# A change to a kernel

A Trainium2 kernel in raw Bass. Each change is traced through the code before it is run; then its result is given, and at the end why.

## The inputs

From the reference program:

~~~python
kernel_name = 'mk_dlrm_tower_d1_rec_r8_8725f2'
~~~

The reference program's inputs, by name, type and shape:

~~~text
dense_ctx: float32 [1024, 16]
ids: int32 [1024, 32]
tbl_0: float32 [1250, 16]
tbl_1: float32 [1000, 16]
tbl_2: float32 [1000, 16]
tbl_3: float32 [1000, 16]
tbl_4: float32 [125000, 16]
tbl_5: float32 [1250, 16]
tbl_6: float32 [12500, 16]
tbl_7: float32 [1000, 16]
tbl_8: float32 [1000, 16]
tbl_9: float32 [12500, 16]
tbl_10: float32 [1000, 16]
tbl_11: float32 [12500, 16]
tbl_12: float32 [12500, 16]
tbl_13: float32 [12500, 16]
tbl_14: float32 [1000, 16]
tbl_15: float32 [1250, 16]
tbl_16: float32 [1000, 16]
tbl_17: float32 [125000, 16]
tbl_18: float32 [1250, 16]
tbl_19: float32 [1000, 16]
tbl_20: float32 [12500, 16]
tbl_21: float32 [12500, 16]
tbl_22: float32 [12500, 16]
tbl_23: float32 [1250, 16]
tbl_24: float32 [125000, 16]
tbl_25: float32 [1000, 16]
tbl_26: float32 [125000, 16]
tbl_27: float32 [1000, 16]
tbl_28: float32 [12500, 16]
tbl_29: float32 [125000, 16]
tbl_30: float32 [1250, 16]
tbl_31: float32 [1000, 16]
W_top1: float32 [208, 512]
b_top1: float32 [512]
W_top2: float32 [512, 256]
b_top2: float32 [256]
W_top3: float32 [256, 1]
L0_rec_W0: float32 [32, 32, 64]
L0_rec_W1: float32 [32, 64, 64]
L0_rec_W2: float32 [32, 64, 64]
~~~

## The kernel

This version passes the check below.

~~~python
from contextlib import ExitStack
import numpy as np
import concourse.bass as bass
from concourse import mybir
F32 = mybir.dt.float32
I32 = mybir.dt.int32
U32 = mybir.dt.uint32
ALU = mybir.AluOpType
ACT = mybir.ActivationFunctionType
AX_X = mybir.AxisListType.X
P = 128
FIELDS = 32
DIM = 16
BATCH = 1024
MAPS = 64
SAMPLES = 64
COLS = SAMPLES * DIM
HALF = 512
SH = SAMPLES // 2
STREAMS = BATCH // SAMPLES
TB = 2 * SAMPLES
TILES = BATCH // TB
GROUPS = P // FIELDS
GATHERS = SAMPLES // GROUPS
ROWS = 2 * FIELDS
NCH = FIELDS * MAPS // P
BASES = [1, 5, 9, 13, 0, 2, 3, 4, 6, 7, 8, 10, 11, 12, 14, 15]
L0CH = 4
H1, H2 = 512, 256
DENSE = 16
ZD_ROWS = MAPS + DENSE
Y_ROW = 96
ZD_BUFS = 3
ZG_BUFS = 4
DMA_RING = 8192
ORDER = [(0, 0), (0, 1), (1, 0), (0, 2), (1, 1), (1, 2)]
for _t in range(1, TILES):
    ORDER += [(2 * _t + s, layer) for layer in range(3) for s in range(2)]
POOL_CHUNKS = {(0, 0): 0, (1, 0): 0, (0, 1): 4, (1, 1): 2, (0, 2): 4, (1, 2): 2}
POOL_CHUNKS_FIRST = {(0, 0): 0, (1, 0): 0, (0, 1): 0, (1, 1): 4, (0, 2): 0, (1, 2): 4}
GATHERS_BEFORE = 8
GATHERS_AFTER = [1, 1, 1, 1, 4, 4, 1, 1, 1, 1, 4, 4]
GATHERS_FIRST = 64
GATHERS_AFTER_FIRST = [2] * 8
class Plan:
    def __init__(self):
        self.dve, self.pool, self.merged = [], [], []
        nd = ng = 0
        for stream, layer in ORDER:
            n = L0CH if layer == 0 else NCH
            split = n - (POOL_CHUNKS if stream > 1 else POOL_CHUNKS_FIRST)[stream % 2, layer]
            dve = [("dve", nd + i, j, min(2, split - j)) for i, j in enumerate(range(0, split, 2))]
            pool = [("pool", ng + i, j, 1) for i, j in enumerate(range(split, n))]
            merged, taken = [], 0
            for i, item in enumerate(dve):
                merged.append(item)
                while taken < len(pool) and (taken + 1) * len(dve) <= (i + 1) * (len(pool) + 1):
                    merged.append(pool[taken])
                    taken += 1
            self.dve.append(dve)
            self.pool.append(pool)
            self.merged.append(merged + pool[taken:])
            nd += len(dve)
            ng += len(pool)
PLAN = Plan()
def phase_of(stream, layer):
    return ORDER.index((stream, layer))
def before_in_slot(q):
    same = [x for x in range(q) if ORDER[x][0] % 2 == ORDER[q][0] % 2]
    return same[-1] if same else None
def evacuations(q):
    return sum(layer < 2 for _, layer in ORDER[:q + 1])
def build_cin_tower(nc, ids, dense_t, tables, w0a, w0b, w12, wtop1, btop1, wtop2, btop2, wtop3, eye, out):
    with ExitStack() as ctx:
        def sb(name, shape, dt=F32):
            return ctx.enter_context(nc.sbuf_tensor(name, shape, dt))
        def psum(name, shape):
            return ctx.enter_context(nc.psum_tensor(name, shape, F32))
        def sem(name):
            return ctx.enter_context(nc.semaphore(name))
        rolled = sb("rolled", [P, 2, NCH, COLS])
        zd = sb("zd", [P, ZD_BUFS, 2, COLS])
        zg = sb("zg", [P, ZG_BUFS, COLS])
        xk_sb = sb("xk_sb", [P, 2, COLS])
        base = sb("base", [P, COLS])
        relu_ab = sb("relu_ab", [P, 2, HALF])
        emb = sb("emb", [P, 2, GATHERS * DIM])
        ids_sb = sb("ids_sb", [P, 1 + STREAMS * GATHERS], I32)
        index = sb("index", [P, STREAMS * GATHERS], I32)
        w0 = sb("w0", [P, L0CH + 1, MAPS])
        w12_sb = sb("w12_sb", [P, 2, NCH, MAPS])
        wt1a = sb("wt1a", [P, H1])
        wt1b = sb("wt1b", [ZD_ROWS, H1])
        wt2 = sb("wt2", [P, H1 // P, H2])
        wt3 = sb("wt3", [P, H2 // P])
        bt1 = sb("bt1", [P, H1 // P])
        bt2 = sb("bt2", [P, H2 // P])
        eye_sb = sb("eye_sb", [P, P])
        zpart = sb("zpart", [P, 2, 3, 2, SH])
        z01 = sb("z01", [P, TB])
        z2d_y = sb("z2d_y", [P, BATCH])
        h1 = sb("h1", [P, H1 // P, TB])
        h2 = sb("h2", [P, H2 // P, TB])
        z2d, y_sb = z2d_y[0:ZD_ROWS, :], z2d_y[Y_ROW:Y_ROW + 1, :]
        w0rev = zg[:, 0, 0:L0CH * MAPS].rearrange("p (j k) -> p j k", k=MAPS)
        acc = psum("acc", [P, 2, HALF])
        xk_ps = psum("xk_ps", [P, 2, COLS])
        stage = psum("stage", [P, HALF])
        mlp = psum("mlp", [P, HALF])
        scratch = nc.dram_tensor("x0_scratch", [STREAMS, ROWS, COLS], F32, kind="Internal").ap()
        first_ids_in = sem("first_ids_in")
        later_ids_in = sem("later_ids_in")
        first_index = sem("first_index")
        later_index = sem("later_index")
        w0_in = sem("w0_in")
        w0_ready = sem("w0_ready")
        const_in = sem("const_in")
        const_count = 16 * 10
        gathered = [sem("gathered_a"), sem("gathered_b")]
        scratch_in = [sem("scratch_a_in"), sem("scratch_b_in")]
        base_in = sem("base_in")
        rolled_in = [[sem(f"rolled_{'ab'[s]}{j}_in") for j in range(NCH)] for s in range(2)]
        base_ps = sem("base_ps")
        squares_ready = sem("squares_ready")
        zd_ready = sem("zd_ready")
        zd_used = sem("zd_used")
        zg_ready = sem("zg_ready")
        zg_used = sem("zg_used")
        xk_ps_ready = sem("xk_ps_ready")
        xk_sb_ready = sem("xk_sb_ready")
        relu_ready = sem("relu_ready")
        reduced = sem("reduced")
        zsum_done = sem("zsum_done")
        zsum_sb = sem("zsum_sb")
        h1_done = sem("h1_done")
        h1_sb = sem("h1_sb")
        h2_done = sem("h2_done")
        h2_sb = sem("h2_sb")
        y_done = sem("y_done")
        y_ready = sem("y_ready")
        last_z01_done = sem("last_z01_done")
        last_z01_sb = sem("last_z01_sb")
        last_z2_done = sem("last_z2_done")
        last_z2_sb = sem("last_z2_sb")
        last_h1_done = sem("last_h1_done")
        last_h1_sb = sem("last_h1_sb")
        last_h2_done = sem("last_h2_done")
        last_h2_sb = sem("last_h2_sb")
        out_done = sem("out_done")
        block = ctx.enter_context(nc.Block())
        def repeated(x, w):
            return bass.AP(x.tensor, x.offset, [x.ap[0], [0, w], x.ap[-1]])
        def by_half(x):
            return x.rearrange("p (s h b) -> p s h b", s=2, h=2)
        last_h1_bank = [xk_ps[:, 0, 0:TB], xk_ps[:, 0, HALF:HALF + TB], stage[:, 0:TB], acc[:, 0, 0:TB]]
        last_h2_bank = [mlp[:, 0:TB], acc[:, 1, 0:TB]]
        last_y_bank = xk_ps[0:1, 0, 0:TB]
        @block.sync
        def _(sp):
            def store_scratch(i):
                sp.wait_ge(gathered[i % 2], 16 * GATHERS * (i // 2 + 1))
                for copy in range(2):
                    sp.dma_start(scratch[i, copy * FIELDS:(copy + 1) * FIELDS, :].rearrange(
                        "f (g c) -> (f g) c", g=GROUPS), emb[:, i % 2, :]).then_inc(scratch_in[i % 2], 16)
            def rows_from(first, i, step):
                return bass.AP(scratch.tensor, scratch.offset + (i * ROWS + first) * COLS,
                               [[COLS, FIELDS], [step * COLS, GROUPS], [1, COLS]])
            def load_stream(i):
                s = i % 2
                sp.wait_ge(scratch_in[s], 32 * (i // 2 + 1))
                if i > 0:
                    sp.wait_ge(base_ps, 2 * i)
                    sp.wait_ge(squares_ready, i)
                sp.dma_start(base[:, :], rows_from(0, i, 0)).then_inc(base_in, 16)
                order = PLAN.merged[phase_of(i - 2, 2) if i > 1 else phase_of(i, 1)]
                for who, n, first, w in order:
                    if i > 1:
                        sp.wait_ge(zd_ready if who == "dve" else zg_ready, n + 1)
                    for j in range(first, first + w):
                        sp.dma_start(rolled[:, s, j, :], rows_from(BASES[j], i, 1)).then_inc(rolled_in[s][j], 16)
            sp.dma_start(ids_sb[:, 0:1 + GATHERS], ids[:, 0:1 + GATHERS]).then_inc(first_ids_in, 16)
            sp.dma_start(ids_sb[:, 1 + GATHERS:], ids[:, 1 + GATHERS:]).then_inc(later_ids_in, 16)
            sp.dma_start(w0[:, :, :], w0a).then_inc(w0_in, 16)
            sp.dma_start(w0rev, w0b).then_inc(w0_in, 16)
            sp.dma_start(w12_sb[:, 0, :, :], w12[0]).then_inc(const_in, 16)
            sp.dma_start(w12_sb[:, 1, :, :], w12[1]).then_inc(const_in, 16)
            sp.dma_start(eye_sb[:, :], eye).then_inc(const_in, 16)
            sp.dma_start(wt1a[:, :], wtop1[0:P, :]).then_inc(const_in, 16)
            sp.dma_start(wt1b[:, :], wtop1[P:P + ZD_ROWS, :]).then_inc(const_in, 16)
            sp.dma_start(wt2[:, :, :], wtop2.rearrange("(c p) n -> p c n", p=P)).then_inc(const_in, 16)
            sp.dma_start(wt3[:, :], wtop3).then_inc(const_in, 16)
            sp.dma_start(bt1[:, :], btop1).then_inc(const_in, 16)
            sp.dma_start(bt2[:, :], btop2).then_inc(const_in, 16)
            sp.dma_start(z2d[MAPS:ZD_ROWS, :], dense_t).then_inc(const_in, 16)
            store_scratch(0)
            load_stream(0)
            store_scratch(1)
            load_stream(1)
            for t in range(1, TILES):
                store_scratch(2 * t)
                store_scratch(2 * t + 1)
                load_stream(2 * t)
                load_stream(2 * t + 1)
            sp.wait_ge(y_ready, TILES)
            sp.dma_start(out.rearrange("b o -> o b"), y_sb[:, :]).then_inc(out_done, 16)
            sp.wait_ge(out_done, 16)
        @block.gpsimd
        def _(pool):
            def gather(g):
                i, c = g // GATHERS, g % GATHERS
                if c == 0:
                    if i == 1:
                        pool.wait_ge(later_index, 1)
                    if i > 1:
                        pool.wait_ge(scratch_in[i % 2], 32 * (i // 2))
                pool.indirect_dma_start(emb[:, i % 2, c * DIM:(c + 1) * DIM], None, tables,
                                        bass.IndirectOffsetOnAxis(index[:, g:g + 1].bitcast(U32), 0)
                                        ).then_inc(gathered[i % 2], 16)
            def product(q, n, j):
                stream, layer = ORDER[q]
                s = stream % 2
                if n >= ZG_BUFS:
                    pool.wait_ge(zg_used, n - ZG_BUFS + 1)
                if layer == 1:
                    pool.wait_ge(rolled_in[s][j], 16 * (stream // 2 + 1))
                nc.gpsimd.tensor_tensor(zg[:, n % ZG_BUFS, :], rolled[:, s, j, :], xk_sb[:, s, :],
                                        ALU.mult).then_inc(zg_ready, 1)
            total = STREAMS * GATHERS
            pool.wait_ge(first_index, 1)
            done = 0
            for t in range(TILES):
                for g in range(done, min(total, done + (GATHERS_BEFORE if t else GATHERS_FIRST))):
                    gather(g)
                    done = g + 1
                after = iter(GATHERS_AFTER if t else GATHERS_AFTER_FIRST)
                for q in range(6 * t, 6 * t + 6):
                    if PLAN.pool[q]:
                        pool.wait_ge(xk_sb_ready, 4 * evacuations(before_in_slot(q)))
                    for _, n, j, _ in PLAN.pool[q]:
                        product(q, n, j)
                        for g in range(done, min(total, done + next(after))):
                            gather(g)
                            done = g + 1
        @block.vector
        def _(dve):
            dve.wait_ge(first_ids_in, 16)
            nc.vector.tensor_tensor(index[:, 0:GATHERS], ids_sb[:, 1:1 + GATHERS],
                                    ids_sb[:, 0:1].to_broadcast([P, GATHERS]), ALU.add).then_inc(first_index, 1)
            dve.wait_ge(later_ids_in, 16)
            nc.vector.tensor_tensor(index[:, GATHERS:], ids_sb[:, 1 + GATHERS:],
                                    ids_sb[:, 0:1].to_broadcast([P, (STREAMS - 1) * GATHERS]),
                                    ALU.add).then_inc(later_index, 1)
            dve.wait_ge(w0_in, 32)
            nc.vector.tensor_tensor(w0[:, 0:L0CH, :], w0[:, 0:L0CH, :], w0rev,
                                    ALU.add).then_inc(w0_ready, 1)
            def reduce_d(q):
                stream, layer = ORDER[q]
                s, t = stream % 2, stream // 2
                if layer == 0 and s == 0 and t > 1:
                    dve.wait_ge(zsum_done, t - 1)
                dve.wait_ge(relu_ready, q + 1)
                nc.vector.tensor_reduce(zpart[:, t % 2, layer, s, :],
                                        relu_ab[:, s, :].rearrange("p (b d) -> p b d", d=DIM),
                                        AX_X, ALU.add).then_inc(reduced, 1)
            sums_first = {(1, 3): 0, (3, 1): 1, (3, 4): 2, (4, 4): 3, (5, 4): 4}
            sums_after = {(1, 1): -1, (2, 2): 0, (2, 5): 1, (3, 4): 2, (4, 4): 3, (5, 4): 4}
            for t in range(TILES):
                for k in range(6):
                    q = 6 * t + k
                    stream, layer = ORDER[q]
                    s = stream % 2
                    if layer == 0:
                        dve.wait_ge(base_ps, 2 * (stream + 1))
                    else:
                        dve.wait_ge(xk_ps_ready, 4 * evacuations(before_in_slot(q)))
                    for x, (_, n, j, w) in enumerate(PLAN.dve[q]):
                        if n >= ZD_BUFS:
                            dve.wait_ge(zd_used, n - ZD_BUFS + 1)
                        for c in range(j, j + w):
                            if layer == 0 or (layer == 1 and c >= L0CH):
                                dve.wait_ge(rolled_in[s][c], 16 * (stream // 2 + 1))
                        nc.vector.tensor_tensor(zd[:, n % ZD_BUFS, 0:w, :], rolled[:, s, j:j + w, :],
                                                repeated(xk_ps[:, s, :], w), ALU.mult).then_inc(zd_ready, 1)
                        which = (sums_first if t == 0 else sums_after).get((k, x))
                        if which is not None:
                            reduce_d(6 * t + which)
            reduce_d(6 * TILES - 1)
        @block.scalar
        def _(act):
            def base_to_ps(i):
                s = i % 2
                act.wait_ge(base_in, 16 * (i + 1))
                for h in range(2):
                    nc.scalar.copy(xk_ps[:, s, h * HALF:(h + 1) * HALF],
                                   base[:, h * HALF:(h + 1) * HALF]).then_inc(base_ps, 1)
                nc.scalar.activation(xk_sb[:, s, :], base[:, :], ACT.Square).then_inc(squares_ready, 1)
            def evacuate(q):
                stream, layer = ORDER[q]
                s = stream % 2
                who, n, _, _ = PLAN.merged[q][-1]
                act.wait_ge(zd_used if who == "dve" else zg_used, n + 1)
                if layer < 2:
                    for dst, ready in ((xk_ps, xk_ps_ready), (xk_sb, xk_sb_ready)):
                        for h in range(2):
                            for copy in range(2):
                                nc.scalar.activation(
                                    dst[copy * MAPS:(copy + 1) * MAPS, s, h * HALF:(h + 1) * HALF],
                                    acc[h * MAPS:(h + 1) * MAPS, s, :], ACT.Relu).then_inc(ready, 1)
                before = before_in_slot(q)
                if before is not None:
                    act.wait_ge(reduced, before + 1)
                nc.scalar.activation(relu_ab[:, s, :], acc[:, s, :], ACT.Relu).then_inc(relu_ready, 1)
            def zsum_to_sb(m):
                act.wait_ge(zsum_done, m + 1)
                nc.scalar.copy(z01[:, :], mlp[:, 0:TB]).then_inc(zsum_sb, 1)
                nc.scalar.copy(z2d[0:MAPS, m * TB:(m + 1) * TB], mlp[0:MAPS, TB:2 * TB]).then_inc(zsum_sb, 1)
            def h1_to_sb(m):
                act.wait_ge(h1_done, m + 1)
                for c in range(H1 // P):
                    nc.scalar.activation(h1[:, c, :], mlp[:, c * TB:(c + 1) * TB], ACT.Relu,
                                         bias=bt1[:, c:c + 1]).then_inc(h1_sb, 1)
            def h2_to_sb(m):
                act.wait_ge(h2_done, m + 1)
                for c in range(H2 // P):
                    nc.scalar.activation(h2[:, c, :], mlp[:, c * TB:(c + 1) * TB], ACT.Relu,
                                         bias=bt2[:, c:c + 1]).then_inc(h2_sb, 1)
            def y_to_sb(m):
                act.wait_ge(y_done, m + 1)
                nc.scalar.copy(y_sb[:, m * TB:(m + 1) * TB], mlp[0:1, 0:TB]).then_inc(y_ready, 1)
            base_to_ps(0)
            evacuate(0)
            base_to_ps(1)
            evacuate(1)
            evacuate(2)
            evacuate(3)
            base_to_ps(2)
            evacuate(4)
            evacuate(5)
            base_to_ps(3)
            act.wait_ge(const_in, const_count)
            for t in range(1, TILES):
                last = t == TILES - 1
                q = 6 * t
                evacuate(q)
                evacuate(q + 1)
                zsum_to_sb(t - 1)
                evacuate(q + 2)
                h1_to_sb(t - 1)
                evacuate(q + 3)
                h2_to_sb(t - 1)
                evacuate(q + 4)
                if not last:
                    base_to_ps(2 * t + 2)
                y_to_sb(t - 1)
                if last:
                    act.wait_ge(last_z01_done, 1)
                    nc.scalar.copy(z01[:, :], stage[:, 0:TB]).then_inc(last_z01_sb, 1)
                evacuate(q + 5)
                if not last:
                    base_to_ps(2 * t + 3)
            m = TILES - 1
            act.wait_ge(last_z2_done, 1)
            nc.scalar.copy(z2d[0:MAPS, m * TB:], mlp[0:MAPS, TB:2 * TB]).then_inc(last_z2_sb, 1)
            for c in range(H1 // P):
                act.wait_ge(last_h1_done, c + 1)
                nc.scalar.activation(h1[:, c, :], last_h1_bank[c], ACT.Relu, bias=bt1[:, c:c + 1]
                                     ).then_inc(last_h1_sb, 1)
            for c in range(H2 // P):
                act.wait_ge(last_h2_done, c + 1)
                nc.scalar.activation(h2[:, c, :], last_h2_bank[c], ACT.Relu, bias=bt2[:, c:c + 1]
                                     ).then_inc(last_h2_sb, 1)
            act.wait_ge(y_done, TILES)
            nc.scalar.copy(y_sb[:, m * TB:], last_y_bank).then_inc(y_ready, 1)
        @block.tensor
        def _(pe):
            def phase(q):
                stream, layer = ORDER[q]
                s = stream % 2
                merged = PLAN.merged[q]
                before = before_in_slot(q)
                if before is not None:
                    pe.wait_ge(relu_ready, before + 1)
                for i, (who, n, j, w) in enumerate(merged):
                    pe.wait_ge(zd_ready if who == "dve" else zg_ready, n + 1)
                    for c in range(w):
                        weights = w0[:, j + c, :] if layer == 0 else w12_sb[:, layer - 1, j + c, :]
                        z = zd[:, n % ZD_BUFS, c, :] if who == "dve" else zg[:, n % ZG_BUFS, :]
                        for h in range(2):
                            end = nc.tensor.matmul(acc[h * MAPS:(h + 1) * MAPS, s, :], weights,
                                                   z[:, h * HALF:(h + 1) * HALF],
                                                   start=(i == 0 and c == 0),
                                                   stop=(i == len(merged) - 1 and c == w - 1))
                    end.then_inc(zd_used if who == "dve" else zg_used, 1)
                    if layer == 0 and i == 0:
                        pe.wait_ge(squares_ready, stream + 1)
                        for h in range(2):
                            nc.tensor.matmul(acc[h * MAPS:(h + 1) * MAPS, s, :], w0[:, L0CH, :],
                                             xk_sb[:, s, h * HALF:(h + 1) * HALF], start=False, stop=False)
            def half_sums(m, dst, layer):
                for h in range(2):
                    end = nc.tensor.matmul(by_half(dst)[:, :, h, :], eye_sb[:, h * MAPS:(h + 1) * MAPS],
                                           zpart[:, m % 2, layer, :, :], start=True, stop=True)
                return end
            def zsum(m):
                pe.wait_ge(reduced, 6 * (m + 1))
                if m > 0:
                    pe.wait_ge(y_ready, m)
                half_sums(m, mlp[0:MAPS, 0:TB], 0)
                half_sums(m, mlp[MAPS:P, 0:TB], 1)
                half_sums(m, mlp[0:MAPS, TB:2 * TB], 2).then_inc(zsum_done, 1)
            def mlp1(m):
                pe.wait_ge(zsum_sb, 2 * (m + 1))
                for c in range(H1 // P):
                    dst = mlp[:, c * TB:(c + 1) * TB]
                    nc.tensor.matmul(dst, wt1a[:, c * P:(c + 1) * P], z01[:, :], start=True, stop=False)
                    end = nc.tensor.matmul(dst, wt1b[:, c * P:(c + 1) * P], z2d[:, m * TB:(m + 1) * TB],
                                           start=False, stop=True)
                end.then_inc(h1_done, 1)
            def mlp2(m):
                pe.wait_ge(h1_sb, 4 * (m + 1))
                for c in range(H2 // P):
                    for k in range(H1 // P):
                        end = nc.tensor.matmul(mlp[:, c * TB:(c + 1) * TB], wt2[:, k, c * P:(c + 1) * P],
                                               h1[:, k, :], start=(k == 0), stop=(k == H1 // P - 1))
                end.then_inc(h2_done, 1)
            def mlp3(m):
                pe.wait_ge(h2_sb, 2 * (m + 1))
                for k in range(H2 // P):
                    end = nc.tensor.matmul(mlp[0:1, 0:TB], wt3[:, k:k + 1], h2[:, k, :],
                                           start=(k == 0), stop=(k == H2 // P - 1))
                end.then_inc(y_done, 1)
            pe.wait_ge(w0_ready, 1)
            pe.wait_ge(const_in, const_count)
            for q in range(6):
                phase(q)
            for t in range(1, TILES):
                q = 6 * t
                phase(q)
                phase(q + 1)
                zsum(t - 1)
                phase(q + 2)
                mlp1(t - 1)
                phase(q + 3)
                mlp2(t - 1)
                phase(q + 4)
                mlp3(t - 1)
                if t == TILES - 1:
                    pe.wait_ge(reduced, q + 4)
                    half_sums(t, stage[0:MAPS, 0:TB], 0)
                    half_sums(t, stage[MAPS:P, 0:TB], 1).then_inc(last_z01_done, 1)
                phase(q + 5)
            m = TILES - 1
            pe.wait_ge(last_z01_sb, 1)
            pe.wait_ge(relu_ready, 6 * m + 5)
            for c in range(H1 // P):
                nc.tensor.matmul(last_h1_bank[c], wt1a[:, c * P:(c + 1) * P], z01[:, :], start=True, stop=False)
            pe.wait_ge(y_ready, m)
            pe.wait_ge(reduced, 6 * TILES)
            half_sums(m, mlp[0:MAPS, TB:2 * TB], 2).then_inc(last_z2_done, 1)
            pe.wait_ge(last_z2_sb, 1)
            for c in range(H1 // P):
                nc.tensor.matmul(last_h1_bank[c], wt1b[:, c * P:(c + 1) * P], z2d[:, m * TB:],
                                 start=False, stop=True).then_inc(last_h1_done, 1)
            for k in range(H1 // P):
                pe.wait_ge(last_h1_sb, k + 1)
                for c in range(H2 // P):
                    end = nc.tensor.matmul(last_h2_bank[c], wt2[:, k, c * P:(c + 1) * P], h1[:, k, :],
                                           start=(k == 0), stop=(k == H1 // P - 1))
                    if k == H1 // P - 1:
                        end.then_inc(last_h2_done, 1)
            for k in range(H2 // P):
                pe.wait_ge(last_h2_sb, k + 1)
                end = nc.tensor.matmul(last_y_bank, wt3[:, k:k + 1], h2[:, k, :],
                                       start=(k == 0), stop=(k == H2 // P - 1))
            end.then_inc(y_done, 1)
def layout(inputs):
    p = np.arange(P)
    base = np.array(BASES)
    m = (base[:, None] + p[None, :] % 4 + p[None, :] // 4) % FIELDS
    h = np.broadcast_to(p % MAPS, m.shape)
    w12 = np.stack([np.asarray(inputs[f"L0_rec_W{n}"])[m, h].transpose(1, 0, 2) for n in (1, 2)])
    W0 = np.asarray(inputs["L0_rec_W0"])
    h0 = np.broadcast_to(p // 4, m.shape)
    w0a = np.zeros((P, L0CH + 1, MAPS), np.float32)
    w0a[:, 0:L0CH] = W0[m, h0].transpose(1, 0, 2)[:, 0:L0CH]
    w0a[0:P:4, L0CH] = W0[np.arange(FIELDS), np.arange(FIELDS)]
    w0b = np.array(W0[h0, m].transpose(1, 0, 2)[:, 0:L0CH])
    w0b[3:P:4, L0CH - 1] = 0.0
    tables = [np.asarray(inputs[f"tbl_{f}"]) for f in range(FIELDS)]
    first = np.concatenate([[0], np.cumsum([len(x) for x in tables])[:-1]]).astype(np.int32)
    ids = np.asarray(inputs["ids"]).reshape(STREAMS, GROUPS, GATHERS, FIELDS).transpose(3, 1, 0, 2)
    ids = np.concatenate([np.repeat(first, GROUPS)[:, None], ids.reshape(P, STREAMS * GATHERS)], axis=1)
    return {
        "ids": ids.astype(np.int32),
        "dense_t": np.asarray(inputs["dense_ctx"]).T,
        "tables": np.concatenate(tables),
        "w0a": w0a, "w0b": w0b, "w12": w12,
        "wtop1": np.asarray(inputs["W_top1"]), "btop1": np.asarray(inputs["b_top1"]).reshape(-1, P).T,
        "wtop2": np.asarray(inputs["W_top2"]), "btop2": np.asarray(inputs["b_top2"]).reshape(-1, P).T,
        "wtop3": np.asarray(inputs["W_top3"]).reshape(-1, P).T,
        "eye": np.eye(P, dtype=np.float32),
    }
def kernel(**inputs):
    from concourse import bacc
    from concourse.bass_utils import run_bass_kernel_spmd
    arrays = {f"{k}_in": np.ascontiguousarray(v) for k, v in layout(inputs).items()}
    nc = bacc.Bacc("TRN2", target_bir_lowering=False, num_devices=1,
                   dynamic_dma_scratch_size=DMA_RING)
    aps = {k[:-3]: nc.dram_tensor(k, v.shape, mybir.dt.from_np(v.dtype), kind="ExternalInput").ap()
           for k, v in arrays.items()}
    out = nc.dram_tensor("y_out", (BATCH, 1), F32, kind="ExternalOutput").ap()
    build_cin_tower(nc, out=out, **aps)
    r = run_bass_kernel_spmd(nc, [arrays], core_ids=[0])
    return r.results[0]["y_out"]
~~~

## The check

Each version is built for the chip and then run in the instruction-level simulator with its race detector on. The run must end, and the outputs must be finite and agree with the reference within bounds. A version can fail by a data race, a semaphore race, a deadlock, NaN or inf, wrong values, a read of memory that it has not written, or a refusal by the build. The simulator fills memory that was never written with NaN and refuses most reads of bytes that still belong to an earlier tile. The race detector takes semaphore waits and drains, with what follows from them, as order. Queue order serves between TensorE's matmuls and transposes, except in the row-tile case below; on another engine it does not order a compute instruction's write after an earlier compute instruction's read, whatever the distance. It also counts as data races, when nothing orders them, two engines on one PSUM bank and 32-partition quadrant, reads included; two matmuls from different row tiles of one tiling mode into one bank and quadrant; and two Pool instructions in which different Q7 cores both read or both write the same 16 partitions, the cores being counted from each operand's start partition. A wait on an engine's compute instruction covers its earlier compute instructions. Most reads of SBUF or PSUM bytes last written under another tensor's name are refused, padding included.

## Change 1, to the kernel above

~~~diff
--- before.py
+++ after.py
@@ -33,15 +33,17 @@
 ZD_BUFS = 3
 ZG_BUFS = 4
 DMA_RING = 8192
-ORDER = [(0, 0), (0, 1), (1, 0), (0, 2), (1, 1), (1, 2)]
+ORDER = [(0, 0), (0, 1), (1, 0), (0, 2), (1, 1)]
 for _t in range(1, TILES):
-    ORDER += [(2 * _t + s, layer) for layer in range(3) for s in range(2)]
+    ORDER += [(2 * _t, 0), (2 * _t - 1, 2), (2 * _t, 1), (2 * _t + 1, 0), (2 * _t, 2), (2 * _t + 1, 1)]
+ORDER += [(STREAMS - 1, 2)]
+HEAD = 5
 POOL_CHUNKS = {(0, 0): 0, (1, 0): 0, (0, 1): 4, (1, 1): 2, (0, 2): 4, (1, 2): 2}
 POOL_CHUNKS_FIRST = {(0, 0): 0, (1, 0): 0, (0, 1): 0, (1, 1): 4, (0, 2): 0, (1, 2): 4}
-GATHERS_BEFORE = 8
-GATHERS_AFTER = [1, 1, 1, 1, 4, 4, 1, 1, 1, 1, 4, 4]
-GATHERS_FIRST = 64
-GATHERS_AFTER_FIRST = [2] * 8
+SUMS_AFTER = [5, 5, 4]
+GATHERS_FIRST = 2 * 2 * GATHERS
+GATHERS_BEFORE = 5
+GATHERS_AFTER = {1: [4, 4], 2: [0, 0, 2, 6], 4: [1, 1, 1, 1], 5: [3, 4]}
 class Plan:
     def __init__(self):
         self.dve, self.pool, self.merged = [], [], []
@@ -68,6 +70,13 @@
 def before_in_slot(q):
     same = [x for x in range(q) if ORDER[x][0] % 2 == ORDER[q][0] % 2]
     return same[-1] if same else None
+def sums_at():
+    items = [(q, x) for q in range(len(ORDER)) for x in range(len(PLAN.dve[q]))]
+    at = []
+    for q, (_, layer) in enumerate(ORDER):
+        i = items.index((q, len(PLAN.dve[q]) - 1)) + SUMS_AFTER[layer]
+        at.append(items[i] if i < len(items) else None)
+    return at
 def evacuations(q):
     return sum(layer < 2 for _, layer in ORDER[:q + 1])
 def build_cin_tower(nc, ids, dense_t, tables, w0a, w0b, w12, wtop1, btop1, wtop2, btop2, wtop3, eye, out):
@@ -196,7 +205,11 @@
             load_stream(0)
             store_scratch(1)
             load_stream(1)
-            for t in range(1, TILES):
+            store_scratch(2)
+            load_stream(2)
+            store_scratch(3)
+            load_stream(3)
+            for t in range(2, TILES):
                 store_scratch(2 * t)
                 store_scratch(2 * t + 1)
                 load_stream(2 * t)
@@ -228,19 +241,23 @@
             total = STREAMS * GATHERS
             pool.wait_ge(first_index, 1)
             done = 0
-            for t in range(TILES):
-                for g in range(done, min(total, done + (GATHERS_BEFORE if t else GATHERS_FIRST))):
+            def gathers(n):
+                nonlocal done
+                for g in range(done, min(total, done + n)):
                     gather(g)
                     done = g + 1
-                after = iter(GATHERS_AFTER if t else GATHERS_AFTER_FIRST)
-                for q in range(6 * t, 6 * t + 6):
-                    if PLAN.pool[q]:
-                        pool.wait_ge(xk_sb_ready, 4 * evacuations(before_in_slot(q)))
-                    for _, n, j, _ in PLAN.pool[q]:
-                        product(q, n, j)
-                        for g in range(done, min(total, done + next(after))):
-                            gather(g)
-                            done = g + 1
+            gathers(GATHERS_FIRST)
+            for q in range(len(ORDER)):
+                k = (q - HEAD) % 6
+                more = q >= HEAD + 2
+                if more and k == 0:
+                    gathers(GATHERS_BEFORE)
+                if PLAN.pool[q]:
+                    pool.wait_ge(xk_sb_ready, 4 * evacuations(before_in_slot(q)))
+                for x, (_, n, j, _) in enumerate(PLAN.pool[q]):
+                    product(q, n, j)
+                    if more and k in GATHERS_AFTER:
+                        gathers(GATHERS_AFTER[k][x])
         @block.vector
         def _(dve):
             dve.wait_ge(first_ids_in, 16)
@@ -262,29 +279,27 @@
                 nc.vector.tensor_reduce(zpart[:, t % 2, layer, s, :],
                                         relu_ab[:, s, :].rearrange("p (b d) -> p b d", d=DIM),
                                         AX_X, ALU.add).then_inc(reduced, 1)
-            sums_first = {(1, 3): 0, (3, 1): 1, (3, 4): 2, (4, 4): 3, (5, 4): 4}
-            sums_after = {(1, 1): -1, (2, 2): 0, (2, 5): 1, (3, 4): 2, (4, 4): 3, (5, 4): 4}
-            for t in range(TILES):
-                for k in range(6):
-                    q = 6 * t + k
-                    stream, layer = ORDER[q]
-                    s = stream % 2
-                    if layer == 0:
-                        dve.wait_ge(base_ps, 2 * (stream + 1))
-                    else:
-                        dve.wait_ge(xk_ps_ready, 4 * evacuations(before_in_slot(q)))
-                    for x, (_, n, j, w) in enumerate(PLAN.dve[q]):
-                        if n >= ZD_BUFS:
-                            dve.wait_ge(zd_used, n - ZD_BUFS + 1)
-                        for c in range(j, j + w):
-                            if layer == 0 or (layer == 1 and c >= L0CH):
-                                dve.wait_ge(rolled_in[s][c], 16 * (stream // 2 + 1))
-                        nc.vector.tensor_tensor(zd[:, n % ZD_BUFS, 0:w, :], rolled[:, s, j:j + w, :],
-                                                repeated(xk_ps[:, s, :], w), ALU.mult).then_inc(zd_ready, 1)
-                        which = (sums_first if t == 0 else sums_after).get((k, x))
-                        if which is not None:
-                            reduce_d(6 * t + which)
-            reduce_d(6 * TILES - 1)
+            sums = sums_at()
+            for q, (stream, layer) in enumerate(ORDER):
+                s = stream % 2
+                if layer == 0:
+                    dve.wait_ge(base_ps, 2 * (stream + 1))
+                else:
+                    dve.wait_ge(xk_ps_ready, 4 * evacuations(before_in_slot(q)))
+                for x, (_, n, j, w) in enumerate(PLAN.dve[q]):
+                    if n >= ZD_BUFS:
+                        dve.wait_ge(zd_used, n - ZD_BUFS + 1)
+                    for c in range(j, j + w):
+                        if layer == 0 or (layer == 1 and c >= L0CH):
+                            dve.wait_ge(rolled_in[s][c], 16 * (stream // 2 + 1))
+                    nc.vector.tensor_tensor(zd[:, n % ZD_BUFS, 0:w, :], rolled[:, s, j:j + w, :],
+                                            repeated(xk_ps[:, s, :], w), ALU.mult).then_inc(zd_ready, 1)
+                    for r in range(q):
+                        if sums[r] == (q, x):
+                            reduce_d(r)
+            for r in range(len(ORDER)):
+                if sums[r] is None:
+                    reduce_d(r)
         @block.scalar
         def _(act):
             def base_to_ps(i):
@@ -330,34 +345,26 @@
             base_to_ps(0)
             evacuate(0)
             base_to_ps(1)
-            evacuate(1)
-            evacuate(2)
-            evacuate(3)
-            base_to_ps(2)
-            evacuate(4)
-            evacuate(5)
-            base_to_ps(3)
-            act.wait_ge(const_in, const_count)
-            for t in range(1, TILES):
-                last = t == TILES - 1
-                q = 6 * t
+            for q in range(1, len(ORDER)):
+                stream, layer = ORDER[q]
+                k = (q - HEAD) % 6 if q >= HEAD else None
+                m = (q - HEAD) // 6
+                if q == HEAD:
+                    act.wait_ge(const_in, const_count)
+                if q < len(ORDER) - 1:
+                    if k == 2:
+                        zsum_to_sb(m)
+                    if k == 4:
+                        h1_to_sb(m)
+                    if k == 5:
+                        h2_to_sb(m)
                 evacuate(q)
-                evacuate(q + 1)
-                zsum_to_sb(t - 1)
-                evacuate(q + 2)
-                h1_to_sb(t - 1)
-                evacuate(q + 3)
-                h2_to_sb(t - 1)
-                evacuate(q + 4)
-                if not last:
-                    base_to_ps(2 * t + 2)
-                y_to_sb(t - 1)
-                if last:
-                    act.wait_ge(last_z01_done, 1)
-                    nc.scalar.copy(z01[:, :], stage[:, 0:TB]).then_inc(last_z01_sb, 1)
-                evacuate(q + 5)
-                if not last:
-                    base_to_ps(2 * t + 3)
+                if k == 5:
+                    y_to_sb(m)
+                if layer == 2 and stream + 2 < STREAMS:
+                    base_to_ps(stream + 2)
+            act.wait_ge(last_z01_done, 1)
+            nc.scalar.copy(z01[:, :], stage[:, 0:TB]).then_inc(last_z01_sb, 1)
             m = TILES - 1
             act.wait_ge(last_z2_done, 1)
             nc.scalar.copy(z2d[0:MAPS, m * TB:], mlp[0:MAPS, TB:2 * TB]).then_inc(last_z2_sb, 1)
@@ -373,7 +380,7 @@
             nc.scalar.copy(y_sb[:, m * TB:], last_y_bank).then_inc(y_ready, 1)
         @block.tensor
         def _(pe):
-            def phase(q):
+            def phase(q, between=None):
                 stream, layer = ORDER[q]
                 s = stream % 2
                 merged = PLAN.merged[q]
@@ -396,13 +403,15 @@
                         for h in range(2):
                             nc.tensor.matmul(acc[h * MAPS:(h + 1) * MAPS, s, :], w0[:, L0CH, :],
                                              xk_sb[:, s, h * HALF:(h + 1) * HALF], start=False, stop=False)
+                    if between is not None and i == len(merged) * 2 // 3:
+                        between()
             def half_sums(m, dst, layer):
                 for h in range(2):
                     end = nc.tensor.matmul(by_half(dst)[:, :, h, :], eye_sb[:, h * MAPS:(h + 1) * MAPS],
                                            zpart[:, m % 2, layer, :, :], start=True, stop=True)
                 return end
             def zsum(m):
-                pe.wait_ge(reduced, 6 * (m + 1))
+                pe.wait_ge(reduced, phase_of(2 * m + 1, 2) + 1)
                 if m > 0:
                     pe.wait_ge(y_ready, m)
                 half_sums(m, mlp[0:MAPS, 0:TB], 0)
@@ -431,31 +440,29 @@
                 end.then_inc(y_done, 1)
             pe.wait_ge(w0_ready, 1)
             pe.wait_ge(const_in, const_count)
-            for q in range(6):
+            def last_sums():
+                pe.wait_ge(reduced, phase_of(STREAMS - 1, 1) + 1)
+                half_sums(TILES - 1, stage[0:MAPS, 0:TB], 0)
+                half_sums(TILES - 1, stage[MAPS:P, 0:TB], 1).then_inc(last_z01_done, 1)
+            for q in range(HEAD):
                 phase(q)
-            for t in range(1, TILES):
-                q = 6 * t
+            for m in range(TILES - 1):
+                q = HEAD + 6 * m
                 phase(q)
                 phase(q + 1)
-                zsum(t - 1)
-                phase(q + 2)
-                mlp1(t - 1)
+                phase(q + 2, lambda: zsum(m))
                 phase(q + 3)
-                mlp2(t - 1)
-                phase(q + 4)
-                mlp3(t - 1)
-                if t == TILES - 1:
-                    pe.wait_ge(reduced, q + 4)
-                    half_sums(t, stage[0:MAPS, 0:TB], 0)
-                    half_sums(t, stage[MAPS:P, 0:TB], 1).then_inc(last_z01_done, 1)
-                phase(q + 5)
+                phase(q + 4, lambda: mlp1(m))
+                phase(q + 5, lambda: mlp2(m))
+                mlp3(m)
+            phase(len(ORDER) - 1, last_sums)
             m = TILES - 1
             pe.wait_ge(last_z01_sb, 1)
-            pe.wait_ge(relu_ready, 6 * m + 5)
+            pe.wait_ge(relu_ready, len(ORDER) - 1)
             for c in range(H1 // P):
                 nc.tensor.matmul(last_h1_bank[c], wt1a[:, c * P:(c + 1) * P], z01[:, :], start=True, stop=False)
             pe.wait_ge(y_ready, m)
-            pe.wait_ge(reduced, 6 * TILES)
+            pe.wait_ge(reduced, len(ORDER))
             half_sums(m, mlp[0:MAPS, TB:2 * TB], 2).then_inc(last_z2_done, 1)
             pe.wait_ge(last_z2_sb, 1)
             for c in range(H1 // P):
~~~

### Trace

1. Hunks in order.
 - Constants: `ORDER` becomes 5 head phases, 7 groups of six, and a tail. `HEAD = 5`, `SUMS_AFTER`, and the gather budgets are new.
 - `sums_at()` places the reductions among the DVE items.
 - Sync: streams 2 and 3 each get store then load; from t=2 the old pair form stays.
 - Pool: gathers are paced by `k = (q - HEAD) % 6`, with `gathered`, `zg`, `xk_sb_ready`.
 - Vector: one loop over `ORDER`, touching `zd`, `zpart`, `reduced`.
 - Scalar: one loop over q, touching `xk_ps`, `xk_sb`, `mlp`, `z01`.
 - Tensor: `between` callbacks place `zsum`, `mlp1`, `mlp2`, `last_sums` inside phases, in banks `mlp` and `stage`.

2. Phase table. TILES=8, STREAMS=16, GATHERS=16, NCH=16.
 - q0..q4 = (0,0) (0,1) (1,0) (0,2) (1,1).
 - q5..q10 = (2,0) (1,2) (2,1) (3,0) (2,2) (3,1).
 - q11..q16 = (4,0) (3,2) (4,1) (5,0) (4,2) (5,1).
 - q41..q46 = (14,0) (13,2) (14,1) (15,0) (14,2) (15,1), and q47 = (15,2). The length is 48.

3. Are the reductions issued in r order, so that `reduced` counts correctly? DVE items per phase are 2, 8, 2, 8, 6, 2, 6, 6, 2, 6, 7, 2, 7, with starts 0, 2, 10, 12, 20, 26, 28, 34, 40, 42, 48, 55, 57.
 - r0 lands at item 6, r1 at 14, r2 at 16, r3 at 23, r4 at 30, r5 at 32, r6 at 37, r7 at 44, r8 at 46, r9 at 51, r10 at 59.
 - r46 lands at q47 x=4; r47 is None and runs last.
 - The positions strictly increase, and each lies in a later phase than its r, so `range(q)` finds it.

4. Does the middle-of-phase `zsum(0)` block itself? It waits `reduced >= 7`, so r6, which sits after q7 x=3. q7 merged is d0 d1 p0 d2 p1 d3 p2 d4 p3 d5; the callback runs at i = 10*2//3 = 6, after d3 and p2. r6 needs only `relu_ready >= 7` from evacuate(6), which ACT issues before `zsum_to_sb(0)`. No cycle here. Its matmuls go to `mlp`, a different bank from the open `acc` group, so the Trainium skill's PSUM rule that `first_mm` clears bits only in its own bank leaves that sum alone.

5. The other callbacks: `mlp1(0)` in q9 waits `zsum_sb >= 2`, issued by ACT at q7. `mlp2(0)` in q10 waits `h1_sb >= 4`, issued before evacuate(9). `mlp3(0)` waits `h2_sb >= 2`, issued before evacuate(10). Each reuse of `mlp` has a wait on the reader. For `zpart`, r11 waits `zsum_done >= 1`, so slot 0 is free.

6. The first gathers. `gathers(GATHERS_FIRST)` issues g=0..63, streams 0 to 3. Stream 2's first waits `scratch_in[0] >= 32`, stream 3's waits `scratch_in[1] >= 32`. `store_scratch(0)` and `store_scratch(1)` need only earlier gathers, and `load_stream(0)`/`load_stream(1)` wait on no phase products. All 64 can finish. `load_stream(2)` waits for the q3 items, reachable; then `store_scratch(3)` follows. `load_stream(3)` waits for q6 items; DVE passes q5 because `base_to_ps(2)` comes right after evacuate(3) and stream 2 is already loaded.

7. When are the gathers for streams 4 and 5 (g=64..95) issued? `more` starts at q7.
 - q7, k=2: [0,0,2,6], done = 72.
 - q9, k=4: four of 1, done = 76.
 - q10, k=5: 3 then 4, done = 79, then 83.
 - q11, k=0: 5, done = 88.
 - q12, k=1: 4 then 4, done = 92, then 96.

 Stream 4 completes in q10. Stream 5 is g=80..95 and completes only after the second product of q12.

8. Who needs stream 5? The sync loop at t=2 runs `store_scratch(2 * t)`, `store_scratch(2 * t + 1)`, `load_stream(2 * t)`. `store_scratch(5)` waits `gathered[1] >= 16 * 16 * 3 = 768`, every gather of stream 5. Only then does the same queue reach `load_stream(4)` and its base DMA, which brings `base_in` from 64 to 80.

9. Who waits for that base? ACT in q9: `if layer == 2 and stream + 2 < STREAMS: base_to_ps(stream + 2)`. q9 is (2,2), so ACT runs evacuate(9), then `base_to_ps(4)` with `base_in >= 80`, and only afterwards reaches evacuate(10).

10. Can Pool reach the q12 gathers without evacuate(10)? Before q12's products it runs `pool.wait_ge(xk_sb_ready, 4 * evacuations(before_in_slot(q)))`. The previous slot-1 phase before q12 (3,2) is q10 (3,1). Phases with layer below 2 up to q10 are q0, q1, q2, q4, q5, q7, q8, q10: eight, so the wait is for 32. With ACT stopped after evacuate(9), seven have been evacuated and the value is 28. The Square in `base_to_ps` increments `squares_ready`, not this semaphore. `PLAN.pool[12]` holds two products, so the wait is really emitted.

11. The cycle is: ACT `base_to_ps(4)` needs the stream 4 base DMA. SP is held at `store_scratch(5)`, which needs the last eight gathers of stream 5. Pool is held before q12 for `xk_sb_ready >= 32`, which needs evacuate(10), behind `base_to_ps(4)` on ACT. Does another writer of any of these exist? `base_in` is raised only in `load_stream`, `gathered` only in `gather`, and `xk_sb_ready` only in `evacuate`. None breaks the ring. `store_scratch(4)` passes, since 79 already covers g=79, but that does not release `load_stream(4)`.

12. Is it timing dependent? No. All four links are program order on a queue or a count with one producer, so every schedule reaches it. DVE also stops at q11 on `base_ps >= 10`, and PE at q11 on `zd_ready`.

13. The tail, briefly. `last_sums` in q47 runs at i=6 of d0 d1 d2 p0 d3 d4 p1 d5 d6 and needs r46, which follows d4; that is consistent. The final matmuls wait `last_z01_sb`, after evacuate(47), so reuse of `xk_ps`, `stage` and `acc` is ordered. The new operands keep their previous shapes and memories.

14. Weighing. The reductions, MLP callbacks and tail hold. The certain fault is the cycle among ACT, SP and Pool at streams 4 and 5. No earlier race or unwritten read appeared in the places traced. The forecast is a deadlock about a quarter of the way through the phases.

Verdict before the run: it deadlocks (chance of passing: 3 in 100).

### Result

The version deadlocked.

~~~text
DeadlockException: Deadlock detected!
simulate(): machine quiescent with 25 timeline(s) still parked — deadlock:
  core 0 I-178: parked on SemWait { wait: SyncWait { sync_type: semaphore, id: 108, ant_name: Some("gathered_b"), wait_mode: sem_ge_imm, wait_value: Some(768), wait_reg: None }, receive_overhead_ns: 0 }
  core 0 I-1811: parked on SemWait { wait: SyncWait { sync_type: semaphore, id: 144, ant_name: Some("base_ps"), wait_mode: sem_ge_imm, wait_value: Some(10), wait_reg: None }, receive_overhead_ns: 11 }
  core 0 I-2570: parked on SemWait { wait: SyncWait { sync_type: semaphore, id: 111, ant_name: Some("base_in"), wait_mode: sem_ge_imm, wait_value: Some(80), wait_reg: None }, receive_overhead_ns: 8 }
[cut]
~~~

## Trying a fix

Step 11 found this cycle: SP's `gathered_b` 768 is `store_scratch(5)`, ACT's `base_in` 80 is `base_to_ps(4)`, and DVE's `base_ps` 10 is q11. The rest is cut. SP must issue `load_stream(4)` before waiting for stream 5; every t needs that order.

~~~diff
--- before.py
+++ after.py
@@ -212,6 +212,6 @@
             for t in range(2, TILES):
                 store_scratch(2 * t)
+                load_stream(2 * t)
                 store_scratch(2 * t + 1)
-                load_stream(2 * t)
                 load_stream(2 * t + 1)
             sp.wait_ge(y_ready, TILES)
~~~

Stream 4's last gather, g=79, follows q10's second product, which needs only `xk_sb_ready >= 28` and `zg_used >= 14`. The stream 4 base then frees ACT; evacuate(10) frees q12's gathers for stream 5. The budget sums to 32 per six phases, so the pattern repeats, ending with g=255 in q42. Later stores could delay Pool, but g=112 in q16 needs only `store_scratch(5)`. A race hidden beyond q11 is the remaining risk. Chance of passing: 91 in 100.

The patched version passed the check.

The run confirms that SP's new order ends the deadlock and exposes no fault the check finds; nothing ran on a chip. It cures the fault, giving up the odd stream's early store, now behind the even stream's loads. Issuing stream 5's gathers by q10 through the budgets is another place to mend, untested. In the forecast, "needs only" is false: q10's products are layer 1 and also wait `rolled_in[1][j] >= 32`.

## Why change 1 failed

A DMA queue issues in program order, so a wait for a later stream's gathers also holds an earlier stream's load. Before the change the store order was the same, but the budgets reached 96 gathers after the first product of the (3, 1) phase, before ACT came to `base_to_ps(4)`. A chip would hang too: the hang page of the Trainium skill names unsatisfiable semaphore waits.

The trace in hindsight. The forecast was right, for the real cause. Steps 7 to 11 decided it.

Step 11 is false in "79 already covers g=79": a `done` of 79 ends at g=78. The gather g=79 follows the second q10 product, when `done` becomes 83; `store_scratch(4)` still passes, as SP's printed wait in `store_scratch(5)` shows.

Step 12 is false in "PE at q11 on `zd_ready`": `mlp3(0)` comes first and waits `h2_sb >= 2`, which `h2_to_sb(0)` gives only after `base_to_ps(4)`, so PE stops there.

The patched version's pass fits the ring of step 11: with stream 4's load ahead of stream 5's store, it no longer closes.

To carry over. When phases are reordered across engines whose queues also carry prefetch work, count for each stream which phase issues its last gather. Where a wait for a later stream's gathers stands ahead of an earlier stream's load on the DMA-issuing queue, check that those gathers can all be issued and finish without anything that needs that load.
